# A change to a kernel

A Trainium2 kernel in raw Bass for eight cores. Each change is traced through the code before it is run; then its result is given, and at the end why.

## The inputs

From the reference program:

~~~python
kernel_name = 'mk_flamingo_gated_d1_seqx_r4_c58f4e'
~~~

The reference program's inputs, by name, type and shape, before any split over the cores:

~~~text
x: float32 [4, 1024, 256]
ctx_1024: float32 [4, 77, 256]
mask_BxS2_ff1: float32 [4, 77]
g_xattn: float32 [1]
g_ffn: float32 [1]
L0_xattn_wq: float32 [256, 256]
L0_xattn_wk: float32 [256, 256]
L0_xattn_wv: float32 [256, 256]
L0_xattn_ln_gamma: float32 [256]
L0_xattn_ln_beta: float32 [256]
L0_xattn_dense_w: float32 [256, 256]
L0_xattn_dense_b: float32 [256]
L0_ffn_wqkv: float32 [2, 256, 1536]
L0_ffn_q_scale: float32 [2, 64]
L0_ffn_k_scale: float32 [2, 64]
L0_ffn_wo: float32 [2, 512, 256]
L0_ffn_ln_g: float32 [2, 256]
L0_ffn_ln_b: float32 [2, 256]
L0_ffn_w1: float32 [2, 256, 1364]
L0_ffn_b1: float32 [2, 1364]
L0_ffn_w2: float32 [2, 682, 256]
L0_ffn_b2: float32 [2, 256]
~~~

## The kernel

This version passes the check below. Parts that the changes do not touch are left out, as marked.

~~~python
from contextlib import ExitStack
import numpy as np
import concourse.bass as bass
from concourse import mybir
from concourse.alu_op_type import AluOpType as ALU
ACT = mybir.ActivationFunctionType
AX = mybir.AxisListType
F32 = mybir.dt.float32
BF16 = mybir.dt.bfloat16
F32R = mybir.dt.float32r
P = 128
D = 256
DC = D // P
NB, S = 4, 1024
CTX = 77
LAYERS = 2
EPS5, EPS6 = 1e-5, 1e-6
XH, XD = 16, 16
XHC = P // XD
KVC = P + XHC
ROWS_OF_HEAD = S * XD // D
QT = S // P
H, HD = 8, 64
INNER = H * HD
HP = H // 2
HID = 682
MC = 114
NM = -(-HID // MC)
MW = [MC] * (NM - 1) + [HID - MC * (NM - 1)]
AW = DC * 3 * INNER + HP * D
MASKED = -1e30
NCORES = 8
T = 6
OWN = T - 1
FIRST_OUT = OWN * P
SECOND_AT = S - T * P
XHN = T * P // ROWS_OF_HEAD
GROUPS = ((1, 2), (3, 4, 5))
GMAX = max(len(g) for g in GROUPS)
NG = len(GROUPS)
XG = QT // 2
W1_PIECES = 4
YG = 2
NYG = T // YG
# ... lines 45 to 67 left out
def block_diagonal():
    f = np.arange(P)[:, None] // XD
    c = np.concatenate([np.arange(P) // XD, np.arange(XHC)])[None, :]
    return np.repeat((f == c).astype(np.float32)[:, None, :], DC, 1)
ROW = {"gamma": 0, "beta": D, "dense_b": 2 * D, "gates": 3 * D}
ROW["b2"] = ROW["gates"] + 2
ROW["qk_scale"] = ROW["b2"] + LAYERS * D
ROW_W = ROW["qk_scale"] + LAYERS * 2 * HD
COL = {"q_gamma": 0, "q_beta": DC, "mask": 2 * DC, "halo": 2 * DC + 1, "ln": 2 * DC + 2}
COL["b1"] = COL["ln"] + LAYERS * 2 * DC
COL_W = COL["b1"] + LAYERS * 2 * NM
def program(nc, ctx_in, x_seq, x_own, xw_in, dw, rows_in, cols_in, kv_rows_in, wqkv, wo, w1, w2,
            tables_in, masks_in, blocks_in, ident_in, out):
    ctx = ExitStack()
    with ctx:
# ... lines 83 to 89 left out
        def sem(name):
            return ctx.enter_context(nc.semaphore(name))
        def sems(names):
            return [sem(n) for n in names.split()]
# ... lines 94 to 106 left out
        def attn_views(w):
            return (w[:, 0:DC * 3 * INNER].rearrange("p (c n) -> p c n", c=DC),
                    w[:, DC * 3 * INNER:AW].rearrange("p (c n) -> p c n", c=HP))
        def w1_view(w):
            return w[:, :].rearrange("p (c n) -> p c n", c=DC)
# ... lines 112 to 116 left out
        XW = T * P + 2
# ... lines 118 to 137 left out
        NMAX = GMAX * P
# ... lines 139 to 153 left out
        ps = [ctx.enter_context(nc.psum_tensor(f"ps{i}", [P, 512], F32)) for i in range(8)]
# ... lines 155 to 179 left out
        NORM_TILES = {"lnx": (XG, 2), "lnq": (XG, 2), "lno": (YG, NYG), "lnf": (YG, NYG)}
# ... lines 181 to 202 left out
        halo_normed, ones_set, x1_gated = sems("halo_normed ones_set x1_gated")
        hT_ps, hT_ready, hTlo_ready, v_proj, k_proj, q_proj, v_ready = sems(
            "hT_ps hT_ready hTlo_ready v_proj k_proj q_proj v_ready")
        k_squared, k_summed, k_clipped, k_inverted = sems("k_squared k_summed k_clipped k_inverted")
        q_squared, q_summed, q_clipped, q_inverted = sems("q_squared q_summed q_clipped q_inverted")
        q_prod, khat_ready, k_prod, qT_ps, kT_ps, q_hi, q_lo, k_hi, k_lo = sems(
            "q_prod khat_ready k_prod qT_ps kT_ps q_hi q_lo k_hi k_lo")
        mask_ready, scored, maxed, exped, pT_ps, pTA_ready, pTB_ready, pv_done = sems(
            "mask_ready scored maxed exped pT_ps pTA_ready pTB_ready pv_done")
# ... lines 212 to 218 left out
        HALF_SPLIT = ((0, 0), (0, 1), (1, 0))
        def f32(ap):
            return ap.bitcast(F32)
        def attn_parts():
            return [tuple(w[:, :, i * INNER:(i + 1) * INNER] for w in (wqkv_in, *wqkv_s)) for i in range(3)]\
                + [(wo_in, *wo_s)]
        def kv_before(l, t):
            return t if l == 0 else T + t - 1
        def q_before(l, t):
            return l * OWN + t - 1
        def first_tile(l):
            return 0 if l == 0 else 1
        def row(name, width, at=0, parts=P):
            return rows[0:parts, ROW[name] + at:ROW[name] + at + width]
        def col(name, at=0, width=1, parts=P):
            return cols[0:parts, COL[name] + at:COL[name] + at + width]
        def inputs_ready(l, t):
            return t + 1 if l == 0 else T + OWN * (l - 1) + t
        def k_bank(t):
            return ps[5] if t else ps[0]
        def kT_bank(t):
            return ps[5] if t else ps[2]
        def v_bank(t):
            return ps[6] if t else ps[1]
        def linv_bank(t):
            return ps[4] if t + 1 < T else ps[5]
        def xT_bank(k, i):
            return ps[(0, 6)[k] + i]
        def queries_bank(k, i):
            return ps[(2, 6)[k] + i]
        def xqT_bank(k, i):
            return ps[(0, 2)[k] + i]
        def y_bank(t):
            return ps[(0, 1, 2, 3, 7, 4)[t]][:, 0:D]
        def group_width(g):
            return len(GROUPS[g]) * P
        def hnT_bank(g, c):
            return ps[6][:, c * group_width(g):(c + 1) * group_width(g)] if g == 0 else ps[5 - c][:, 0:group_width(g)]
        def hidden_bank(g, m, part):
            if g == 0:
                return ps[(5, 4, 0, 1, 2, 3)[m]][:, part * group_width(g):(part + 1) * group_width(g)]
            return ps[2 * (m % 2) + part][:, 0:group_width(g)]
        def output_bank(t):
            return ps[{1: 7, 2: 6, 3: 7, 4: 0, 5: 1}[t]][:, 0:D]
        def value_slot(l, t):
            return t if l == 0 else max(t - 1, 0)
        def head_of(a, i):
            return 4 * a + 2 * (i % 2) + i // 2
        def score_of(a, i):
            return ps[2 * a + i // 2][:, i % 2 * D:(i % 2 + 1) * D]
        @block.sync
        def _(sp):
            x_view = x_seq.rearrange("(w p) d -> p w d", p=P)
            sp.dma_start(xq[:, 0:XG, :], x_view[:, 0:XG, :]).then_inc(d_xq[0], 16)
            sp.dma_start(ident[:, :], ident_in).then_inc(d_ctx, 16)
            sp.dma_start(ctx_sb[:, :], ctx_in).then_inc(d_ctx, 16)
            sp.dma_start(xw[:, :, :], xw_in).then_inc(d_xw, 16)
            sp.dma_start(xq[:, XG:QT, :], x_view[:, XG:QT, :]).then_inc(d_xq[1], 16)
            sp.dma_start(cols[:, :], cols_in).then_inc(d_cols, 16)
            sp.dma_start(kv_rows[:, :, :], kv_rows_in.partition_broadcast(CTX)).then_inc(d_rows, 16)
            sp.dma_start(rows[:, :], rows_in.partition_broadcast(P)).then_inc(d_rows, 16)
            sp.dma_start(blocks[:, :, :], blocks_in).then_inc(d_blocks, 16)
            sp.dma_start(dw_sb[:, :, :], dw.rearrange("(c p) n -> p c n", p=P)).then_inc(d_dense, 16)
            sp.dma_start(state[:, :, :], x_own.rearrange("(w p) d -> p w d", p=P)).then_inc(d_own, 16)
            def load_qkv_weights(l):
                sp.dma_start(wqkv_in, wqkv[l].rearrange("(c p) n -> p c n", p=P)).then_inc(d_attn_w, 16)
            def load_output_weights(l):
                sp.dma_start(wo_in, wo[l].rearrange("(c p) n -> p c n", p=P)).then_inc(d_output_w, 16)
            def load_ffn_weights(l):
                sp.dma_start(w1_in, w1[l].rearrange("(c p) n -> p c n", p=P)).then_inc(d_ffn_w, 16)
                sp.dma_start(w2_in[0:MC, 0:NM - 1, :], w2[l][0:MC * (NM - 1), :].rearrange("(m p) n -> p m n", p=MC))\
                  .then_inc(d_ffn_w, 16)
                sp.dma_start(w2_in[0:MW[-1], NM - 1, :], w2[l][MC * (NM - 1):HID, :]).then_inc(d_ffn_w, 16)
            def load_shifted(l, t):
                half = slice(P, D)
                sp.wait_ge(x_attn, q_before(l, t) + 1)
                if l:
                    sp.wait_ge(hn_ready, q_before(l - 1, t) + 1)
                sp.dma_start(shifted[1:P - 1, t, :], state[0:P - 2, t, half]).then_inc(d_shifted[t], 16)
                sp.dma_start(shifted[P - 1:P, t, :], state[P - 2:P - 1, t, half]).then_inc(d_shifted[t], 16)
                sp.dma_start(shifted[0:1, t, :], state[P - 1:P, t - 1, half]).then_inc(d_shifted[t], 16)
            load_qkv_weights(0)
            load_output_weights(0)
            sp.dma_start(tab[:, 0, :, :, :, :], tables_in).then_inc(d_tab, 16)
            load_ffn_weights(0)
            for l in range(LAYERS):
                for t in range(1, T):
                    load_shifted(l, t)
                    if t == T - 3 and l + 1 < LAYERS:
                        sp.wait_ge(q_proj, q_before(l, T - 1) + 1)
                        load_qkv_weights(l + 1)
                if l + 1 < LAYERS:
                    load_output_weights(l + 1)
                    sp.wait_ge(x_ready, T + OWN * (l + 1))
                    load_ffn_weights(l + 1)
            out_view = out.rearrange("(w p) d -> p w d", p=P)
            for t in range(1, T):
                sp.wait_ge(summed_out, t)
                sp.dma_start(out_view[:, t - 1, :], x1[:, t, :]).then_inc(d_out, 16)
            sp.wait_ge(d_out, 16 * OWN)
        @block.gpsimd
        def _(pool):
# ... lines 321 to 325 left out
            def inverse_std(t, k, done):
                pool.wait_ge(ve_done[t], k + 1)
                pool.tensor_tensor(rs_of[t, k][:, :], ve_of[t, k][:, :], minus_half[:, 0:NORM_TILES[t][0]], ALU.pow)\
                    .then_inc(done, 1)
# ... lines 330 to 344 left out
            def split_attn(l, which):
                for i in which:
                    loaded, hi, lo = attn_parts()[i]
                    pool.wait_ge(attn_hi, 4 * l + i + 1)
                    pool.tensor_tensor(lo, loaded, f32(hi), ALU.subtract).then_inc(attn_lo_pool, 1)
# ... lines 350 to 355 left out
            def invert_norms(t, n, half, clipped, inverted):
                c = slice(half * H, half * H + H)
                pool.wait_ge(clipped, n + 1)
                pool.tensor_tensor(rn[:, t % 2, c], ssum[:, c], minus_half[:, 0:H], ALU.pow).then_inc(inverted, 1)
            def invert_k(l, t):
                invert_norms(t, kv_before(l, t), 0, k_clipped, k_inverted)
            def invert_q(l, t):
                invert_norms(t, q_before(l, t), 1, q_clipped, q_inverted)
            def rotate_keys(l, t):
                n = kv_before(l, t)
                pool.wait_ge(khat_ready, n + 1)
                pool.wait_ge(kT_ps, n)
                src = khat[:, :].rearrange("p (h d) -> p h d", h=H)
                pool.tensor_tensor(rot[:, 1, 0, :].rearrange("p (h d) -> p h d", h=H), src,
                                   tab[:, l, t:t + 1, 1, 0, :].to_broadcast((P, H, HD)), ALU.mult)
                dst = rot[:, 1, 1, :].rearrange("p (h a e) -> p h a e", h=H, a=2)
                src = khat[:, :].rearrange("p (h a e) -> p h a e", h=H, a=2)
                for a in range(2):
                    ins = pool.tensor_tensor(
                        dst[:, :, 1 - a, :], src[:, :, a, :],
                        tab[:, l, t:t + 1, 1, 1, a * 32:a * 32 + 32].to_broadcast((P, H, 32)), ALU.mult)
                ins.then_inc(k_prod, 1)
            def split_w1(l, piece, pieces):
                width = DC * 2 * HID // pieces
                part = slice(piece * width, (piece + 1) * width)
                pool.wait_ge(d_ffn_w, (l + 1) * 16 * 3)
                pool.tensor_tensor(w1_hi[:, part], w1_flat[:, part], ones[:, 0:1].to_broadcast((P, width)), ALU.mult)\
                    .then_inc(w1_rounded, 1)
                pool.wait_ge(w1_rounded, l * pieces + piece + 1)
                pool.tensor_tensor(w1_lo[:, part], w1_flat[:, part], f32(w1_hi[:, part]), ALU.subtract)\
                    .then_inc(w1_split, 1)
            def split_w2(l):
                parts = ((slice(0, MC), slice(0, NM - 1)), (slice(0, MW[-1]), slice(NM - 1, NM)))
                for r, m in parts:
                    width = (m.stop - m.start) * D
                    pool.tensor_tensor(w2_s[0][r, m, :].rearrange("p m n -> p (m n)"),
                                       w2_in[r, m, :].rearrange("p m n -> p (m n)"),
                                       ones[r, 0:1].to_broadcast((r.stop, width)), ALU.mult).then_inc(w2_rounded, 1)
                for i, (r, m) in enumerate(parts):
                    pool.wait_ge(w2_rounded, 2 * l + i + 1)
                    pool.tensor_tensor(w2_s[1][r, m, :], w2_in[r, m, :], f32(w2_s[0][r, m, :]),
                                       ALU.subtract).then_inc(w2_split, 1)
            def group_rstd(l, g):
                n = len(GROUPS[g])
                pool.wait_ge(ffn_var, l * NG + g + 1)
                pool.tensor_tensor(frs[:, 0:n], fve[:, 0:n], minus_half[:, 0:n], ALU.pow).then_inc(ffn_rstd, 1)
            def split_hnT(l, g):
                pool.wait_ge(hnT_hi, (l * NG + g) * DC + 1)
                pool.tensor_tensor(hnTl[:, 0, 0:group_width(g)], hnT[:, 0, 0:group_width(g)],
                                   f32(hnTh[:, 0, 0:group_width(g)]), ALU.subtract).then_inc(hnT_lo0, 1)
            def add_b2(l, g):
                for t in GROUPS[g]:
                    pool.wait_ge(hn_ready, q_before(l, t) + 1)
                    if t + 1 < T:
                        pool.wait_ge(d_shifted[t + 1], (l + 1) * 48)
                    pool.tensor_tensor(state[:, t, :], state[:, t, :], row("b2", D, l * D), ALU.add).then_inc(b2_added, 1)
            def split_hid(l, g):
                width = len(GROUPS[g]) * P
                for m in range(NM):
                    pool.wait_ge(hid_hi, (l * NG + g) * NM + m + 1)
                    pool.tensor_tensor(hidl[0:MW[m], m, 0:width], hid[0:MW[m], m, 0:width],
                                       f32(hidh[0:MW[m], m, 0:width]), ALU.subtract).then_inc(hid_lo, 1)
            invert_k(0, 0)
            rstd_and_shift("lnf", 2)
            invert_k(0, 1)
            split_attn(0, (3,))
            pool.wait_ge(ones_set, 1)
            pool.wait_ge(tab_ready, LAYERS)
            for l in range(LAYERS):
                for t in range(1, T):
                    if t == T - 1:
                        group_rstd(l, 0)
                    if t > 1 or l:
                        invert_k(l, t)
                    rotate_keys(l, t)
                    invert_q(l, t)
                    if l and t == 1:
                        split_attn(l, (3,))
                    if t in (2, 3):
                        split_w1(l, 2 * t - 4, W1_PIECES)
                        split_w1(l, 2 * t - 3, W1_PIECES)
                    if t == 4:
                        split_w2(l)
                split_hnT(l, 0)
                add_b2(l, 0)
                split_hid(l, 0)
                group_rstd(l, 1)
                split_hnT(l, 1)
                if l + 1 < LAYERS:
                    split_attn(l + 1, (2,))
                    split_hid(l, 1)
                    add_b2(l, 1)
                else:
                    add_b2(l, 1)
                    split_hid(l, 1)
        @block.scalar
        def _(act):
            act.wait_ge(ctxT_ps, 1)
            act.activation(ctxT[:, :, 0:CTX], ps[5][:, 0:D].rearrange("p (c t) -> p c t", c=DC)[:, :, 0:CTX],
                           ACT.Copy).then_inc(ctxT_ready, 1)
            def normalise(t, k, src, dst):
                for j in range(NORM_TILES[t][0]):
                    act.wait_ge(rs_done[t], k + 1)
                    act.activation(dst(j), src(j), ACT.Identity, bias=nm_of[t, k][:, j:j + 1],
                                   scale=rs_of[t, k][:, j:j + 1]).then_inc(normed[t], 1)
# ... lines 461 to 466 left out
            def q_in(k):
                normalise("lnq", k, lambda j: queries_bank(k, j // 2)[:, (j % 2) * D:(j % 2 + 1) * D], lambda j: qn[:, j, :])
# ... lines 469 to 511 left out
            def copy_hT(l, t):
                act.wait_ge(hT_ps, kv_before(l, t) + 1)
                act.activation(xT[:, 0, :, 1 + t * P:1 + (t + 1) * P], ps[6][:, 0:D].rearrange("p (c t) -> p c t", c=DC),
                               ACT.Copy).then_inc(hT_ready, 1)
            def square_k(l, t):
                n = kv_before(l, t)
                act.wait_ge(k_summed, n)
                act.wait_ge(k_proj, n + 1)
                act.activation(sq[:, 0, :], k_bank(t)[:, :], ACT.Square).then_inc(k_squared, 1)
            def square_q(l, t):
# ... lines 522 to 524 left out
                act.activation(sq[:, 1, :], ps[4][:, :], ACT.Square).then_inc(q_squared, 1)
            def copy_v(l, t):
                act.wait_ge(v_proj, kv_before(l, t) + 1)
                act.activation(values[:, value_slot(l, t), :], v_bank(t)[:, :], ACT.Copy).then_inc(v_ready, 1)
            def round_q(l, t):
                act.wait_ge(qT_ps, q_before(l, t) + 1)
                act.activation(qS[:, 0, :, :], ps[4][:, :].rearrange("p (h t) -> p h t", h=HP), ACT.Copy).then_inc(q_hi, 1)
            def round_k(l, t):
                act.wait_ge(kT_ps, kv_before(l, t) + 1)
                act.activation(kH[:, :, t, :], kT_bank(t)[:, :].rearrange("p (h t) -> p h t", h=HP), ACT.Copy)\
                   .then_inc(k_hi, 1)
            def exps(l, t, a):
                n = q_before(l, t)
                for i in range(4):
                    h = head_of(a, i)
                    act.wait_ge(maxed, 8 * n + 4 * a + i + 1)
                    act.activation(probs[:, a, i, :], probs[:, a, i, :], ACT.Exp, scale=-1.0,
                                   bias=minus_max[:, t % 2, h:h + 1], accum_out=lsum[:, t % 2, h:h + 1]).then_inc(exped, 1)
            def copy_pT(l, t, a):
                n = q_before(l, t)
                act.wait_ge(pT_ps, 2 * n + a + 1)
                act.wait_ge(pv_done, 2 * n)
                for i in range(2):
                    ins = act.activation(pT[:, a, 2 * i:2 * i + 2, :, :],
                                         ps[2 * a + i][:, :].rearrange("p (h b q) -> p h b q", h=2, b=2), ACT.Copy)
                ins.then_inc((pTA_ready, pTB_ready)[a], 1)
            def copy_o(l, t):
                n = q_before(l, t)
                act.wait_ge(pv_done, 2 * n + 2)
                act.wait_ge(on_ready, n)
                act.activation(oraw[:, :, :], ps[7][:, :].rearrange("p (h t) -> p h t", h=HP), ACT.Copy).then_inc(o_copied, 1)
            def step(l, t):
                if t > 1:
                    copy_o(l, t - 1)
                exps(l, t, 0)
                square_k(l, t + 1)
                exps(l, t, 1)
                copy_pT(l, t, 0)
                copy_pT(l, t, 1)
                square_q(l, t + 1)
                if t + 2 < T:
                    copy_hT(l, t + 2)
                round_q(l, t + 1)
                round_k(l, t + 1)
                if t + 2 < T:
                    copy_v(l, t + 2)
            def copy_hnT(l, g):
                act.wait_ge(expanded, (l * NG + g) * 2 * NM)
                for c in range(DC):
                    act.wait_ge(hnT_ps, (l * NG + g) * DC + (DC if g == 0 else c + 1))
                    act.activation(hnT[:, c, 0:group_width(g)], hnT_bank(g, c), ACT.Identity,
                                   bias=col("ln", l * 2 * DC + DC + c), scale=col("ln", l * 2 * DC + c)).then_inc(hnT_ready, 1)
            def gelu(l, g, m):
                act.wait_ge(expanded, (l * NG + g) * 2 * NM + 2 * m + (2 if g == 0 else 1))
                act.wait_ge(hid_ready, (l * NG + g) * NM + (m - 1 if m else 0))
                act.activation(gel[0:MW[m], m % 2, 0:group_width(g)], hidden_bank(g, m, 0)[0:MW[m]], ACT.Gelu,
                               bias=col("b1", l * 2 * NM + NM + m, parts=MW[m])).then_inc(gelu_ready, 1)
            act.preload_act_table_set("natural_log_exp_and_others")
            inner_input(0)
            copy_hT(0, 0)
            copy_hT(0, 1)
            act.wait_ge(y_centred, T)
            square_k(0, 0)
            inner_input(1)
            for l in range(LAYERS):
                if l:
                    act.preload_act_table_set("natural_log_exp_and_others")
                square_k(l, 1)
                if l == 0:
                    inner_input(2)
                    copy_v(l, 0)
                copy_v(l, 1)
                if l == 0:
                    round_k(l, 0)
                square_q(l, 1)
                if l == 0:
                    copy_hT(l, 2)
                round_q(l, 1)
                round_k(l, 1)
                copy_v(l, 2)
                for t in range(1, T - 1):
                    step(l, t)
                copy_o(l, T - 2)
                copy_hnT(l, 0)
                exps(l, T - 1, 0)
                exps(l, T - 1, 1)
                copy_pT(l, T - 1, 0)
                copy_pT(l, T - 1, 1)
                act.preload_act_table_set("gelu_and_others")
                act.wait_ge(pv_done, 2 * q_before(l, T - 1) + 1)
                gelu(l, 0, 0)
                copy_o(l, T - 1)
                for m in range(1, NM):
                    gelu(l, 0, m)
                if l + 1 < LAYERS:
                    round_attn(l + 1)
                copy_hnT(l, 1)
                for m in range(NM):
                    gelu(l, 1, m)
                    if l + 1 < LAYERS:
                        if m == 2:
                            copy_hT(l + 1, 1)
                        if m == 3:
                            round_output(l + 1)
                        if m == 4:
                            copy_hT(l + 1, 2)
        @block.tensor
        def _(pe):
# ... lines 633 to 709 left out
            transposes_q(1)
            key_values()
            pe.wait_ge(key_values_ready, 1)
            attend(0)
            attend(1)
            transposes_att()
            dense()
            def transpose_h(l, t, after, count):
                pe.wait_ge(x_ready, inputs_ready(l, t))
                if count:
                    pe.wait_ge(after, count)
                for c in range(DC):
                    mm = pe.transpose(ps[6][:, c * P:(c + 1) * P], state[:, t, c * P:(c + 1) * P], ident[:, :])
                mm.then_inc(hT_ps, 1)
            def project(l, t, i, bank, done):
                pe.wait_ge(hTlo_ready, kv_before(l, t) + 1)
                for c in range(DC):
                    at = t * P + 1 - c
                    for n, (a, b) in enumerate(HALF_SPLIT):
                        mm = pe.matmul(bank[:, :], xT[:, a, c, at:at + P], wqkv_s[b][:, c, i * INNER:(i + 1) * INNER],
                                       start=(c == n == 0), stop=(c == DC - 1 and n == 2))
                mm.then_inc(done, 1)
            def project_q(l, t):
                project(l, t, 0, ps[4], q_proj)
            def project_k(l, t):
                project(l, t, 1, k_bank(t), k_proj)
            def project_v(l, t):
                project(l, t, 2, v_bank(t), v_proj)
            def transpose_rotated(l, i, bank, done):
                for hp in range(HP):
                    for a in range(2):
                        mm = pe.matmul(bank[:, hp * P:(hp + 1) * P], rot[:, i, a, hp * P:(hp + 1) * P],
                                       ident[:, :], start=(a == 0), stop=(a == 1), is_transpose=True)
                mm.then_inc(done, 1)
            def transpose_q(l, t):
                pe.wait_ge(q_prod, q_before(l, t) + 1)
                pe.wait_ge(q_squared, q_before(l, t) + 1)
                transpose_rotated(l, 0, ps[4], qT_ps)
            def transpose_k(l, t):
                pe.wait_ge(k_prod, kv_before(l, t) + 1)
                transpose_rotated(l, 1, kT_bank(t), kT_ps)
            def score(l, t, a):
                n = q_before(l, t)
                pe.wait_ge((pTA_ready, pTB_ready)[a], n)
                if a == 0:
                    pe.wait_ge(q_hi, n + 1)
                    pe.wait_ge(q_lo, n + 1)
                    pe.wait_ge(k_hi, kv_before(l, t) + 1)
                    pe.wait_ge(k_lo, kv_before(l, t) + 1)
                for j in range(2):
                    for part, (b, keys) in enumerate(((0, kH), (1, kH), (0, kL))):
                        for i in range(2):
                            own = slice(HD * i, HD * i + HD)
                            mm = pe.matmul(score_of(a, 2 * i + j), qS[own, b, 2 * a + j, :],
                                           keys[own, 2 * a + j, t - 1:t + 1, :], start=(part == 0), stop=(part == 2))
                            if j == 1 and part == 2:
                                mm.then_inc(scored, 1)
# ... lines 767 to 775 left out
            def weigh(l, t, a):
                n = q_before(l, t)
                pe.wait_ge((pTA_ready, pTB_ready)[a], n + 1)
                pe.wait_ge(o_copied, n)
                if a == 0:
                    pe.wait_ge(v_ready, kv_before(l, t) + 1)
                for j in range(2):
                    hp = 2 * a + j
                    for b in range(2):
                        for half in range(2):
                            h = 2 * hp + half
                            mm = pe.matmul(ps[7][half * HD:(half + 1) * HD, hp * P:(hp + 1) * P],
                                           values[:, value_slot(l, t - 1 + b), h * HD:(h + 1) * HD],
                                           pT[:, a, 2 * half + j, b, :], start=(b == 0), stop=(b == 1))
                mm.then_inc(pv_done, 1)
            def spread_linv(l, t):
                pe.wait_ge(linv_wide_ready, q_before(l, t) + 1)
                for hp in range(HP):
                    mm = pe.transpose(linv_bank(t)[:, hp * P:(hp + 1) * P],
                                      linv_wide[:, hp * P:(hp + 1) * P], ident[:, :])
                mm.then_inc(linv_spread, 1)
            def project_out(l, t):
                pe.wait_ge(attn_lo_pool, 4 + 2 * l)
                pe.wait_ge(oTlo_ready, q_before(l, t) + 1)
                for hp in range(HP):
                    for n, (a, b) in enumerate(HALF_SPLIT):
                        mm = pe.matmul(ps[6][:, 0:D], oT[:, a, hp, :], wo_s[b][:, hp, :],
                                       start=(hp == n == 0), stop=(hp == HP - 1 and n == 2))
                mm.then_inc(wo_done, 1)
            def step(l, t):
                if t > 1:
                    pe.wait_ge(q_hi, q_before(l, t) + 1)
                    pe.wait_ge(q_lo, q_before(l, t) + 1)
                    spread_linv(l, t - 1)
                score(l, t, 0)
                score(l, t, 1)
                project_k(l, t + 1)
                if t > 1:
                    pe.wait_ge(on_ready, q_before(l, t - 1) + 1)
                project_q(l, t + 1)
                transpose_p(l, t, 0)
                transpose_p(l, t, 1)
                if t > 1:
                    pe.wait_ge(v_ready, kv_before(l, t + 1) + 1)
                    project_out(l, t - 1)
                weigh(l, t, 0)
                if t + 2 < T:
                    if t > 1:
                        transpose_h(l, t + 2, x_attn, q_before(l, t))
                    else:
                        transpose_h(l, t + 2, v_ready, kv_before(l, t + 1) + 1)
                transpose_q(l, t + 1)
                transpose_k(l, t + 1)
                weigh(l, t, 1)
                if t + 2 < T:
                    project_v(l, t + 2)
            def transpose_hn(l, g):
                if g:
                    pe.wait_ge(hid_ready, (l * NG + g - 1) * NM + 2)
                for c in range(DC):
                    for j, t in enumerate(GROUPS[g]):
                        pe.wait_ge(hn_ready, q_before(l, t) + 1)
                        mm = pe.transpose(hnT_bank(g, c)[:, j * P:(j + 1) * P], hn[:, j, c * P:(c + 1) * P], ident[:, :])
                    mm.then_inc(hnT_ps, 1)
            def expand(l, g, m):
                base = l * NG + g
                if g:
                    pe.wait_ge(hid_ready, base * NM + (m - 1 if m else 0))
                for part, off in ((0, HID), (1, 0)):
                    bank = hidden_bank(g, m, part)
                    for c in range(DC):
                        pe.wait_ge((hnT_lo0, hnT_lo1)[c], base + 1)
                        w = slice(off + m * MC, off + m * MC + MW[m])
                        for n, (i, j) in enumerate(HALF_SPLIT):
                            mm = pe.matmul(bank[0:MW[m]], w1_s[i][:, c, w], (hnTh, hnTl)[j][:, c, 0:group_width(g)],
                                           start=(c == n == 0), stop=(c == DC - 1 and n == 2))
                    mm.then_inc(expanded, 1)
            def contract(l, g, j):
                t = GROUPS[g][j]
                for m in range(NM):
                    pe.wait_ge(hid_lo, (l * NG + g) * NM + m + 1)
                    for k, (a, b) in enumerate(HALF_SPLIT):
                        mm = pe.matmul(output_bank(t), (hidh, hidl)[a][0:MW[m], m, j * P:(j + 1) * P],
                                       w2_s[b][0:MW[m], m, :], start=(m == k == 0), stop=(m == NM - 1 and k == 2))
                mm.then_inc(contracted, 1)
            transpose_h(0, 0, None, 0)
            transpose_h(0, 1, hTlo_ready, 1)
            pe.wait_ge(attn_lo_pool, 3)
            project_k(0, 0)
            project_k(0, 1)
            pe.wait_ge(y_centred, T)
            project_q(0, 1)
            project_v(0, 0)
            project_v(0, 1)
            transpose_k(0, 0)
            transpose_h(0, 2, v_ready, kv_before(0, 1) + 1)
            transpose_q(0, 1)
            transpose_k(0, 1)
            project_v(0, 2)
            for l in range(LAYERS):
                for t in range(1, T - 1):
                    step(l, t)
                t = T - 1
                pe.wait_ge(x_attn, q_before(l, t - 1))
                transpose_hn(l, 0)
                pe.wait_ge(q_hi, q_before(l, t) + 1)
                pe.wait_ge(q_lo, q_before(l, t) + 1)
                spread_linv(l, t - 1)
                score(l, t, 0)
                score(l, t, 1)
                pe.wait_ge(w1_split, (l + 1) * W1_PIECES)
                expand(l, 0, 0)
                transpose_p(l, t, 0)
                pe.wait_ge(on_ready, q_before(l, t - 1) + 1)
                expand(l, 0, 1)
                transpose_p(l, t, 1)
                project_out(l, t - 1)
                weigh(l, t, 0)
                weigh(l, t, 1)
                expand(l, 0, 2)
                pe.wait_ge(hid_ready, l * NG * NM + 1)
                spread_linv(l, t)
                expand(l, 0, 3)
                pe.wait_ge(x_attn, q_before(l, t))
                project_out(l, t)
                expand(l, 0, 4)
                expand(l, 0, 5)
                pe.wait_ge(w2_split, (l + 1) * 2)
                contract(l, 0, 0)
                transpose_hn(l, 1)
                pe.wait_ge(x_attn, q_before(l, t) + 1)
                contract(l, 0, 1)
                more = l + 1 < LAYERS
                for m in range(NM):
                    expand(l, 1, m)
                    if more and m == 2:
                        transpose_h(l + 1, 1, x_ready, inputs_ready(l + 1, 2))
                    if more and m == 4:
                        transpose_h(l + 1, 2, hTlo_ready, kv_before(l + 1, 1) + 1)
                if more:
                    pe.wait_ge(attn_lo, 2 * (l + 1))
                    pe.wait_ge(attn_lo_pool, 4 + 2 * l + 1)
                    project_k(l + 1, 1)
                    project_q(l + 1, 1)
                pe.wait_ge(*((x_ready, inputs_ready(l + 1, 1)) if more else (summed_out, 1)))
                contract(l, 1, 0)
                if more:
                    pe.wait_ge(hTlo_ready, kv_before(l + 1, 2) + 1)
                    project_v(l + 1, 1)
                contract(l, 1, 1)
                if more:
                    transpose_q(l + 1, 1)
                    transpose_k(l + 1, 1)
                contract(l, 1, 2)
                if more:
                    pe.wait_ge(v_ready, kv_before(l + 1, 1) + 1)
                    project_v(l + 1, 2)
                    pe.wait_ge(x_ready, inputs_ready(l + 1, T - 1))
        @block.vector
        def _(dve):
            dve.memset(ones[:, :], 1.0).then_inc(ones_set, 1)
            dve.memset(vp[:, :, P:KVC], 1.0).then_inc(vp_ones, 1)
            def stats(t, k, src, eps):
                n = NORM_TILES[t][0]
                for j in range(n):
                    dve.bn_stats(st_of[t, k][:, j, :], src(j)).then_inc(st_done[t], 1)
                dve.wait_ge(st_done[t], n * (k + 1))
                for j in range(n):
                    dve.bn_aggr(mv_of[t, k][:, j, :], st_of[t, k][:, j, :]).then_inc(mv_done[t], 1)
                dve.wait_ge(mv_done[t], n * (k + 1))
                dve.tensor_scalar(nm_of[t, k][:, :], mv_of[t, k][:, :, 0], -1.0, None, ALU.mult)
                dve.tensor_scalar(ve_of[t, k][:, :], mv_of[t, k][:, :, 1], eps, None, ALU.add).then_inc(ve_done[t], 1)
            def x_stats(k):
                dve.wait_ge(d_xq[k], 16)
                stats("lnx", k, lambda j: xq[:, XG * k + j, :], EPS5)
            def q_stats(k):
                dve.wait_ge(queries_ps, 2 * k + 2)
                stats("lnq", k, lambda j: queries_bank(k, j // 2)[:, (j % 2) * D:(j % 2 + 1) * D], EPS6)
            def context_stats():
                dve.wait_ge(ctx_projected, 1)
                for i in range(2):
                    dve.bn_stats(cst[:, i, :], ps[4][0:CTX, i * D:(i + 1) * D]).then_inc(ctx_stats, 1)
# ... lines 958 to 994 left out
                def heads(j):
                    return ps[4 + j][:, 0:DC * KVC].rearrange("p (c n) -> p c n", c=DC)
# ... lines 997 to 1013 left out
            def y_stats(k):
                dve.wait_ge(dense_done, (k + 1) * YG)
                stats("lno", k, lambda j: y_bank(k * YG + j), EPS6)
# ... lines 1017 to 1056 left out
            def split_hT(l, t):
                n = kv_before(l, t)
                dve.wait_ge(hT_ready, n + 1)
                part = slice(1 + t * P, 1 + (t + 1) * P)
                dve.tensor_tensor(xT[:, 1, :, part], ps[6][:, 0:D].rearrange("p (c t) -> p c t", c=DC),
                                  f32(xT[:, 0, :, part]), ALU.subtract).then_inc(hTlo_ready, 1)
            def split_oT(l, t):
                n = q_before(l, t)
                dve.wait_ge(on_ready, n + 1)
                dve.tensor_copy(oT[:, 0, :, :], onorm[:, :, :]).then_inc(oT_ready, 1)
                dve.wait_ge(oT_ready, n + 1)
                dve.tensor_tensor(oT[:, 1, :, :], onorm[:, :, :], f32(oT[:, 0, :, :]), ALU.subtract).then_inc(oTlo_ready, 1)
            def sum_squares(l, n, half, squared, summed, clipped):
# ... lines 1070 to 1075 left out
                dve.tensor_scalar(ssum[:, c], ssum[:, c], 1e-24, (1.0, 1.0 / 64.0)[half], ALU.max, ALU.mult)\
                   .then_inc(clipped, 1)
            def sum_k(l, t):
                sum_squares(l, kv_before(l, t), 0, k_squared, k_summed, k_clipped)
            def sum_q(l, t):
                sum_squares(l, q_before(l, t), 1, q_squared, q_summed, q_clipped)
            def rotate(l, t, i, src, done):
# ... lines 1083 to 1090 left out
                ins.then_inc(done, 1)
            def rotate_queries(l, t):
                n = q_before(l, t)
                dve.wait_ge(q_proj, n + 1)
                dve.wait_ge(qT_ps, n)
                rotate(l, t, 0, ps[4][:, :], q_prod)
            def rotate_halo_keys():
                dve.wait_ge(khat_ready, 1)
                rotate(0, 0, 1, khat[:, :], k_prod)
            def normalise_keys(l, t):
                n = kv_before(l, t)
                dve.wait_ge(k_inverted, n + 1)
                dve.wait_ge(k_prod, n)
                dve.tensor_tensor(khat[:, :].rearrange("p (h d) -> p h d", h=H),
                                  k_bank(t)[:, :].rearrange("p (h d) -> p h d", h=H),
                                  rn[:, t % 2, 0:H].unsqueeze(2).to_broadcast((P, H, HD)), ALU.mult).then_inc(khat_ready, 1)
            def split_q(l, t):
                dve.wait_ge(q_hi, q_before(l, t) + 1)
                dve.tensor_tensor(qS[:, 1, :, :], ps[4][:, :].rearrange("p (h t) -> p h t", h=HP), f32(qS[:, 0, :, :]),
                                  ALU.subtract).then_inc(q_lo, 1)
            def split_k(l, t):
                dve.wait_ge(k_hi, kv_before(l, t) + 1)
                dve.tensor_tensor(kL[:, :, t, :], kT_bank(t)[:, :].rearrange("p (h t) -> p h t", h=HP), f32(kH[:, :, t, :]),
                                  ALU.subtract).then_inc(k_lo, 1)
            def row_max(l, t, a):
                n = q_before(l, t)
                dve.wait_ge(q_inverted, n + 1)
                dve.wait_ge(mask_ready, 1)
                mask = mask_sb[:, min(t - 1, 1), :, :].rearrange("p b k -> p (b k)")
                for i in range(4):
                    h = head_of(a, i)
                    dve.wait_ge(scored, 4 * n + 2 * a + i // 2 + 1)
                    dve.tensor_tensor_reduce(out=probs[:, a, i, :], in0=score_of(a, i), in1=mask,
                                             scale=rn[:, t % 2, H + h:H + h + 1], scalar=-MASKED, op0=ALU.add, op1=ALU.min,
                                             accum_out=minus_max[:, t % 2, h:h + 1]).then_inc(maxed, 1)
            def add_to_state(l, t):
                dve.wait_ge(wo_done, q_before(l, t) + 1)
                dve.tensor_tensor(state[:, t, :], ps[6][:, 0:D], state[:, t, :], ALU.add).then_inc(x_attn, 1)
            def invert_sums(l, t):
                n = q_before(l, t)
                dve.wait_ge(exped, 8 * n + 8)
                dve.reciprocal(linv[:, :], lsum[:, t % 2, :]).then_inc(linv_ready, 1)
                dve.wait_ge(linv_ready, n + 1)
                dve.wait_ge(linv_spread, n)
                dve.tensor_copy(linv_wide[:, :].rearrange("p (h d) -> p h d", h=H),
                                linv[:, :].unsqueeze(2).to_broadcast((P, H, HD))).then_inc(linv_wide_ready, 1)
            def normalise_o(l, t):
                n = q_before(l, t)
                dve.wait_ge(linv_spread, n + 1)
                dve.wait_ge(o_copied, n + 1)
                dve.tensor_tensor(onorm[:, :, :], oraw[:, :, :],
                                  linv_bank(t)[:, :].rearrange("p (h t) -> p h t", h=HP), ALU.mult).then_inc(on_ready, 1)
            def tile_stats(l, g, which):
                dve.wait_ge(ffn_rstd, l * NG + g)
                for j in which:
                    t = GROUPS[g][j]
                    dve.wait_ge(x_attn, q_before(l, t) + 1)
                    dve.bn_stats(fst[:, j, 0, :], state[:, t, 0:P]).then_inc(ffn_stats, 1)
                    dve.wait_ge(d_shifted[t], (l + 1) * 48)
                    dve.bn_stats(fst[:, j, 1, :], shifted[:, t, :]).then_inc(ffn_stats, 1)
            def group_var(l, g):
                n, before = len(GROUPS[g]), q_before(l, GROUPS[g][0])
                dve.wait_ge(ffn_stats, 2 * (before + n))
                for j in range(n):
                    dve.bn_aggr(fmv[:, j, :], fst[:, j, :, :]).then_inc(ffn_moments, 1)
                dve.wait_ge(ffn_moments, before + n)
                dve.tensor_scalar(fve[:, 0:n], fmv[:, 0:n, 1], EPS5, None, ALU.add).then_inc(ffn_var, 1)
            def group_apply(l, g):
                base = l * NG + g
                dve.wait_ge(ffn_rstd, base + 1)
                dve.wait_ge(hnT_ps, base * DC)
                for j, t in enumerate(GROUPS[g]):
                    dve.tensor_scalar(hn[:, j, 0:P], state[:, t, 0:P], fmv[:, j, 0:1], frs[:, j:j + 1],
                                      ALU.subtract, ALU.mult)
                    dve.tensor_scalar(hn[:, j, P:D], shifted[:, t, :], fmv[:, j, 0:1], frs[:, j:j + 1],
                                      ALU.subtract, ALU.mult).then_inc(hn_ready, 1)
            def step(l, t):
                row_max(l, t, 0)
                if t > 1:
                    normalise_o(l, t - 1)
                row_max(l, t, 1)
                if t == T - 2:
                    tile_stats(l, 0, (0, 1))
                    group_var(l, 0)
                sum_k(l, t + 1)
                if t > 1:
                    split_oT(l, t - 1)
                normalise_keys(l, t + 1)
                rotate_queries(l, t + 1)
                if t > 1:
                    add_to_state(l, t - 1)
                sum_q(l, t + 1)
                if t == T - 2:
                    group_apply(l, 0)
                if t + 2 < T:
                    split_hT(l, t + 2)
                invert_sums(l, t)
                split_q(l, t + 1)
                split_k(l, t + 1)
            def round_hnT(l, g):
                width = len(GROUPS[g]) * P
                for c in range(DC):
                    dve.wait_ge(hnT_ready, (l * NG + g) * DC + c + 1)
                    dve.tensor_copy(hnTh[:, c, 0:width], hnT[:, c, 0:width]).then_inc(hnT_hi, 1)
                dve.wait_ge(hnT_hi, (l * NG + g + 1) * DC)
                dve.tensor_tensor(hnTl[:, 1, 0:width], hnT[:, 1, 0:width], f32(hnTh[:, 1, 0:width]), ALU.subtract)\
                   .then_inc(hnT_lo1, 1)
            def gate(l, g, m):
                base, width = l * NG + g, group_width(g)
                dve.wait_ge(gelu_ready, base * NM + m + 1)
                dve.wait_ge(expanded, base * 2 * NM + 2 * m + 2)
                dve.wait_ge(contracted, q_before(l, GROUPS[g][0]))
                dve.scalar_tensor_tensor(out=hid[0:MW[m], m, 0:width], in0=hidden_bank(g, m, 1)[0:MW[m]],
                                         scalar=col("b1", l * 2 * NM + m, parts=MW[m]), in1=gel[0:MW[m], m % 2, 0:width],
                                         op0=ALU.add, op1=ALU.mult).then_inc(hid_ready, 1)
                dve.wait_ge(hid_ready, base * NM + m + 1)
                dve.tensor_copy(hidh[0:MW[m], m, 0:width], hid[0:MW[m], m, 0:width]).then_inc(hid_hi, 1)
            def add_output(l, t):
                n = q_before(l, t)
                if l + 1 < LAYERS:
                    dve.wait_ge(b2_added, n + 1)
                    dve.wait_ge(contracted, n + 1)
                    dve.tensor_tensor(state[:, t, :], output_bank(t), state[:, t, :], ALU.add).then_inc(x_ready, 1)
                else:
                    dve.wait_ge(x1_gated, t)
# ... lines 1216 to 1222 left out
            def split_attn(l, i):
                loaded, hi, lo = attn_parts()[i]
                dve.wait_ge(attn_hi, 4 * l + i + 1)
                dve.tensor_tensor(lo, loaded, f32(hi), ALU.subtract).then_inc(attn_lo, 1)
# ... lines 1227 to 1231 left out
            y_stats(2)
            dve.wait_ge(column_zeroed, 1)
            split_hT(0, 0)
            residual(1)
            split_hT(0, 1)
            centre(2)
            sum_k(0, 0)
            residual(2)
            normalise_keys(0, 0)
            sum_k(0, 1)
            rotate_halo_keys()
            normalise_keys(0, 1)
            rotate_queries(0, 1)
            split_k(0, 0)
            sum_q(0, 1)
            split_hT(0, 2)
            split_q(0, 1)
            split_k(0, 1)
            for l in range(LAYERS):
                last = l + 1 == LAYERS
                for t in range(1, T - 1):
                    step(l, t)
                t = T - 1
                round_hnT(l, 0)
                row_max(l, t, 0)
                normalise_o(l, t - 1)
                row_max(l, t, 1)
                split_oT(l, t - 1)
                add_to_state(l, t - 1)
                invert_sums(l, t)
                gate(l, 0, 0)
                normalise_o(l, t)
                split_oT(l, t)
                gate(l, 0, 1)
                gate(l, 0, 2)
                add_to_state(l, t)
                tile_stats(l, 1, (0, 1))
                gate(l, 0, 3)
                gate(l, 0, 4)
                gate(l, 0, 5)
                tile_stats(l, 1, (2,))
                group_var(l, 1)
                group_apply(l, 1)
                if last:
                    for t in GROUPS[0]:
                        gate_state(l, t)
                round_hnT(l, 1)
                for t in GROUPS[0]:
                    add_output(l, t)
                if not last:
                    split_attn(l + 1, 0)
                    split_attn(l + 1, 1)
                for m in range(NM):
# ... lines 1285 to 1296 left out
                else:
                    sum_k(l + 1, 1)
                    normalise_keys(l + 1, 1)
                    rotate_queries(l + 1, 1)
                    sum_q(l + 1, 1)
                    add_output(l, 3)
# ... lines 1303 to 1306 left out
def kernel(x, ctx_1024, mask_BxS2_ff1, g_xattn, g_ffn, L0_xattn_wq, L0_xattn_wk, L0_xattn_wv, L0_xattn_ln_gamma,
# ... lines 1308 to 1331 left out
        def by_head(a):
            parts = a.reshape(a.shape[:-1] + (XH, XD))
            return np.concatenate([parts[..., h, :] for h in heads], -1)
# ... lines 1335 to 1350 left out
    args = [nc.dram_tensor(n, in_maps[0][n].shape, mybir.dt.from_np(in_maps[0][n].dtype), kind="ExternalInput").ap()
            for n in names]
    out = nc.dram_tensor("out", (OWN * P, D), F32, kind="ExternalOutput").ap()
# ... lines 1354 to 1358 left out
~~~

## The check

Each version is built for the chip and then run in the instruction-level simulator with its race detector on. The run must end, and the outputs must be finite and agree with the reference within bounds. A version can fail by a data race, a semaphore race, a deadlock, NaN or inf, wrong values, a read of memory that it has not written, or a refusal by the build. The simulator fills memory that was never written with NaN and refuses most reads of bytes that still belong to an earlier tile.

## Change 1, to the kernel above

~~~diff
--- before.py
+++ after.py
@@ -428,11 +428,12 @@
                     if t > 1 or l:
                         invert_k(l, t)
                     rotate_keys(l, t)
+                    if t in (2, 3):
+                        split_w1(l, 2 * t - 4, W1_PIECES)
                     invert_q(l, t)
                     if l and t == 1:
                         split_attn(l, (3,))
                     if t in (2, 3):
-                        split_w1(l, 2 * t - 4, W1_PIECES)
                         split_w1(l, 2 * t - 3, W1_PIECES)
                     if t == 4:
                         split_w2(l)
@@ -554,10 +555,8 @@
                 act.wait_ge(on_ready, n)
                 act.activation(oraw[:, :, :], ps[7][:, :].rearrange("p (h t) -> p h t", h=HP), ACT.Copy).then_inc(o_copied, 1)
             def step(l, t):
-                if t > 1:
-                    copy_o(l, t - 1)
                 exps(l, t, 0)
-                square_k(l, t + 1)
+                copy_v(l, t + 1)
                 exps(l, t, 1)
                 copy_pT(l, t, 0)
                 copy_pT(l, t, 1)
@@ -566,8 +565,9 @@
                     copy_hT(l, t + 2)
                 round_q(l, t + 1)
                 round_k(l, t + 1)
+                copy_o(l, t)
                 if t + 2 < T:
-                    copy_v(l, t + 2)
+                    square_k(l, t + 2)
             def copy_hnT(l, g):
                 act.wait_ge(expanded, (l * NG + g) * 2 * NM)
                 for c in range(DC):
@@ -601,10 +601,9 @@
                     copy_hT(l, 2)
                 round_q(l, 1)
                 round_k(l, 1)
-                copy_v(l, 2)
+                square_k(l, 2)
                 for t in range(1, T - 1):
                     step(l, t)
-                copy_o(l, T - 2)
                 copy_hnT(l, 0)
                 exps(l, T - 1, 0)
                 exps(l, T - 1, 1)
@@ -732,6 +731,9 @@
             def project_q(l, t):
                 project(l, t, 0, ps[4], q_proj)
             def project_k(l, t):
+                if t > 1 or l:
+                    pe.wait_ge(k_hi, kv_before(l, t))
+                    pe.wait_ge(k_lo, kv_before(l, t))
                 project(l, t, 1, k_bank(t), k_proj)
             def project_v(l, t):
                 project(l, t, 2, v_bank(t), v_proj)
@@ -803,13 +805,9 @@
                                        start=(hp == n == 0), stop=(hp == HP - 1 and n == 2))
                 mm.then_inc(wo_done, 1)
             def step(l, t):
-                if t > 1:
-                    pe.wait_ge(q_hi, q_before(l, t) + 1)
-                    pe.wait_ge(q_lo, q_before(l, t) + 1)
-                    spread_linv(l, t - 1)
                 score(l, t, 0)
                 score(l, t, 1)
-                project_k(l, t + 1)
+                project_v(l, t + 1)
                 if t > 1:
                     pe.wait_ge(on_ready, q_before(l, t - 1) + 1)
                 project_q(l, t + 1)
@@ -819,16 +817,19 @@
                     pe.wait_ge(v_ready, kv_before(l, t + 1) + 1)
                     project_out(l, t - 1)
                 weigh(l, t, 0)
+                transpose_q(l, t + 1)
                 if t + 2 < T:
                     if t > 1:
                         transpose_h(l, t + 2, x_attn, q_before(l, t))
                     else:
                         transpose_h(l, t + 2, v_ready, kv_before(l, t + 1) + 1)
-                transpose_q(l, t + 1)
                 transpose_k(l, t + 1)
                 weigh(l, t, 1)
+                pe.wait_ge(q_hi, q_before(l, t + 1) + 1)
+                pe.wait_ge(q_lo, q_before(l, t + 1) + 1)
+                spread_linv(l, t)
                 if t + 2 < T:
-                    project_v(l, t + 2)
+                    project_k(l, t + 2)
             def transpose_hn(l, g):
                 if g:
                     pe.wait_ge(hid_ready, (l * NG + g - 1) * NM + 2)
@@ -871,16 +872,13 @@
             transpose_h(0, 2, v_ready, kv_before(0, 1) + 1)
             transpose_q(0, 1)
             transpose_k(0, 1)
-            project_v(0, 2)
+            project_k(0, 2)
             for l in range(LAYERS):
                 for t in range(1, T - 1):
                     step(l, t)
                 t = T - 1
                 pe.wait_ge(x_attn, q_before(l, t - 1))
                 transpose_hn(l, 0)
-                pe.wait_ge(q_hi, q_before(l, t) + 1)
-                pe.wait_ge(q_lo, q_before(l, t) + 1)
-                spread_linv(l, t - 1)
                 score(l, t, 0)
                 score(l, t, 1)
                 pe.wait_ge(w1_split, (l + 1) * W1_PIECES)
@@ -928,8 +926,7 @@
                     transpose_k(l + 1, 1)
                 contract(l, 1, 2)
                 if more:
-                    pe.wait_ge(v_ready, kv_before(l + 1, 1) + 1)
-                    project_v(l + 1, 2)
+                    project_k(l + 1, 2)
                     pe.wait_ge(x_ready, inputs_ready(l + 1, T - 1))
         @block.vector
         def _(dve):
@@ -1165,28 +1162,26 @@
                     dve.tensor_scalar(hn[:, j, P:D], shifted[:, t, :], fmv[:, j, 0:1], frs[:, j:j + 1],
                                       ALU.subtract, ALU.mult).then_inc(hn_ready, 1)
             def step(l, t):
+                sum_k(l, t + 1)
                 row_max(l, t, 0)
+                normalise_keys(l, t + 1)
+                row_max(l, t, 1)
+                rotate_queries(l, t + 1)
                 if t > 1:
-                    normalise_o(l, t - 1)
-                row_max(l, t, 1)
+                    add_to_state(l, t - 1)
                 if t == T - 2:
                     tile_stats(l, 0, (0, 1))
                     group_var(l, 0)
-                sum_k(l, t + 1)
-                if t > 1:
-                    split_oT(l, t - 1)
-                normalise_keys(l, t + 1)
-                rotate_queries(l, t + 1)
-                if t > 1:
-                    add_to_state(l, t - 1)
+                invert_sums(l, t)
                 sum_q(l, t + 1)
                 if t == T - 2:
                     group_apply(l, 0)
                 if t + 2 < T:
                     split_hT(l, t + 2)
-                invert_sums(l, t)
                 split_q(l, t + 1)
                 split_k(l, t + 1)
+                normalise_o(l, t)
+                split_oT(l, t)
             def round_hnT(l, g):
                 width = len(GROUPS[g]) * P
                 for c in range(DC):
@@ -1254,9 +1249,7 @@
                 t = T - 1
                 round_hnT(l, 0)
                 row_max(l, t, 0)
-                normalise_o(l, t - 1)
                 row_max(l, t, 1)
-                split_oT(l, t - 1)
                 add_to_state(l, t - 1)
                 invert_sums(l, t)
                 gate(l, 0, 0)
~~~

### Trace

1. Hunks in order.
 - Pool loop: the first `split_w1` piece of t = 2, 3 moves ahead of `invert_q` (`w1_rounded`, `w1_split`, `q_inverted`).
 - Act `step`: `copy_o` goes from the head (tile t-1) to near the end (tile t). `copy_v(l, t + 1)` replaces the mid-step `square_k`, and `square_k(l, t + 2)` ends the step (ps6, ps7, `sq`, `oraw`).
 - Act main: `square_k(l, 2)` replaces `copy_v(l, 2)`; the trailing `copy_o(l, T - 2)` goes.
 - PE `project_k`: new waits on `k_hi`, `k_lo` for t > 1 or l > 0 (ps5).
 - PE `step`: `spread_linv(l, t)` moves to the tail, `project_v(l, t + 1)` and `project_k(l, t + 2)` swap places, and `transpose_q` precedes `transpose_h` (ps4, ps5, ps6).
 - PE main: `project_k(0, 2)` and `project_k(l + 1, 2)` replace `project_v`; a `v_ready` wait and the late `spread_linv` go.
 - DVE `step`: reordered. `sum_k` is first, `normalise_keys` sits between the two `row_max` calls, `add_to_state` precedes `tile_stats`/`group_var`, and `normalise_o`/`split_oT` of tile t end the step.
 - DVE main: the late `normalise_o`/`split_oT` of tile t-1 go.

2. Pool move. Can `split_w1` ahead of `invert_q(0, 2)` starve anything? It waits `d_ffn_w` ≥ 48, from loads that SP issues before its layer loop, and its own `w1_rounded`. Neither depends on DVE progress. `row_max(0, 2, 0)` merely sees `q_inverted` later. Closed.

3. ps5 in the prologue and step (0,1). `project_k(0, 2)` now waits `k_hi` ≥ 2 and `k_lo` ≥ 2, since `kv_before(0, 2)` = 2. Act posts the second in `round_k(0, 1)`, DVE in `split_k(0, 1)`; both precede their loops. The kT data of tile 1 in ps5 has therefore been read by both engines. `square_k(0, 2)` then waits `k_summed` ≥ 2 and `k_proj` ≥ 3, and both arrive. DVE step 1 begins with `sum_k(0, 2)`, which that square feeds. At the tail, `project_k(0, 3)` waits for 3 and 3, posted by `round_k(0, 2)` and `split_k(0, 2)`, neither of which needs `project_k(0, 3)`.

4. ps6. In step (0,1) `project_v(0, 2)` needs `hTlo_ready` ≥ 3, so `split_hT(0, 2)` has read the bank. `transpose_h(0, 3)` waits `v_ready` ≥ 3, from `copy_v(0, 2)` after `exps(0, 1, 0)` on Act. In step 2, `project_out(0, 1)` waits `v_ready` ≥ 4, and `transpose_h(0, 4)` waits `x_attn` ≥ 1. In layer 1 the explicit wait before tile 2's V projection is gone. `project_k(1, 2)` waits `k_hi` ≥ 7, posted by `round_k(1, 1)`, which Act runs after `copy_v(1, 1)`. The Trainium skill's PSUM page states that the ScalarE queue is strict FIFO, which carries the order.

5. ps4, ps7 and the output chain. `spread_linv(0, 1)` writes ps4 after `q_hi` ≥ 2 and `q_lo` ≥ 2, so the transposed queries of tile 2 have been read. `project_q(0, 3)` waits `on_ready` ≥ 1, posted by `normalise_o(0, 1)` at the end of DVE step 1. `copy_o(0, 1)` waits `pv_done` ≥ 2, and `weigh(0, 2, 0)` waits `o_copied` ≥ 1. `split_oT(0, 2)` overwrites `oT` only after `add_to_state(0, 1)` in the same step waited `wo_done` ≥ 1. No unordered pair appears.

6. Can steps 1 to 3 finish? In step 1, `transpose_q(0, 2)` needs `q_prod` 2 (DVE, after its second `row_max`) and `q_squared` 2 (Act, after `copy_pT`). The copies need `pT_ps`, posted earlier on PE. Then `transpose_h(0, 3)` feeds `copy_hT`, and `round_q`, `round_k`, `split_q`, `split_k` follow. `invert_sums(0, 1)` needs `exped` ≥ 8, `spread_linv` follows it, then `normalise_o`. In step 2, `add_to_state(0, 1)` before `invert_sums` needs `wo_done` 1; PE reaches that through `exped`, `oTlo_ready` and `v_ready` 4, all available. `normalise_keys(0, 3)` needs `k_inverted` ≥ 4, from Pool's t = 3 trip, whose first action is `invert_k(0, 3)`. Step 3 with Pool's t = 4 trip has the same form. `sum_squares`, `rotate`, `square_q` and `transpose_p` are partly left out, so their hidden lines are not judged.

7. Step t = 4 on DVE is the boundary case, because `if t == T - 2` adds `tile_stats` and `group_var`. Its new order is:
 - `sum_k(0, 5)`, then `row_max(0, 4, 0)`
 - `normalise_keys(0, 5)`
 - `row_max(0, 4, 1)`, `rotate_queries(0, 5)`, `add_to_state(0, 3)`
 - `tile_stats(0, 0, (0, 1))`, `group_var(0, 0)`

 `normalise_keys(0, 5)` opens with `dve.wait_ge(k_inverted, n + 1)`, with n = `kv_before(0, 5)` = 5, so it needs 6. The posts are `invert_k(0, 0)`, `invert_k(0, 1)` and the trips t = 2, 3, 4: five in all. The sixth is Pool's `invert_k(0, 5)`.

8. What precedes that post on Pool? The t = 5 trip starts with `if t == T - 1: group_rstd(l, 0)`, and only then `invert_k(l, t)`. `group_rstd(0, 0)` executes `pool.wait_ge(ffn_var, l * NG + g + 1)`, which is ≥ 1. `ffn_var` is incremented only in `group_var`, and its first call is `group_var(0, 0)` in DVE step 4, behind `normalise_keys(0, 5)`. Does the wait hold later Pool work? `invert_k` follows it in the same Pool stream, so its pow is not issued until the wait passes.

9. The cycle: DVE waits `k_inverted` ≥ 6, held by Pool. Pool waits `ffn_var` ≥ 1, held by DVE. Could another engine supply either? `k_inverted` is passed only to `invert_norms` by `invert_k`, and `ffn_var` only appears in `group_var`, so no. The old order ran `group_var` before `sum_k` and `normalise_keys`, so Pool's order was compatible there. The diff leaves the `group_rstd` line in place. The stall needs no particular timing.

10. Remaining place, the tail: PE's `transpose_hn(0, 0)` needs `hn_ready` from `group_apply(0, 0)`, also behind the blocked DVE wait. It adds nothing new.

11. Weighing: the bank and buffer checks in steps 3 to 5 show no race before layer 0, t = 4, and semaphore counts there are unambiguous. The wait cycle of steps 7 to 9 holds on every schedule. The forecast is a deadlock in layer 0, step 4, between VectorE at `normalise_keys(0, 5)` and Pool at `group_rstd(0, 0)`.

Verdict before the run: it deadlocks (chance of passing: 2 in 100).

### Result

The version deadlocked.

~~~text
DeadlockException: Deadlock detected!
simulate(): machine quiescent with 15 timeline(s) still parked — deadlock:
  Core 0: PL waits for DVE, DVE waits for PL.
  Core 0: PL is stuck at I-381 (TensorTensor, kernel.py:401): ffn_var (Sem232) is 0 and must be >= 1. DVE I-4065 (TensorScalarPtr, kernel.py:1154) would add 1, but comes 23 instructions after I-4033, where DVE is stuck; 3 more instructions would add to it.
  Core 0: DVE is stuck at I-4033 (EventSemaphore, just before kernel.py:1101): k_inverted (Sem199) is 5 and must be >= 6. PL I-383 (TensorTensor, kernel.py:359) would add 1, but comes 1 instruction after I-381, where PL is stuck; 5 more instructions would add to it.
  Core 0: PE is stuck at I-1919 (EventSemaphore, just before kernel.py:776): maxed (Sem215) is 28 and must be >= 30. DVE I-4753 (ISA, kernel.py:1120) would add 1, but comes 4 instructions after
~~~

## Trying a fix

Steps 7 to 9 found it: PL I-381 is `group_rstd(0, 0)`, with `ffn_var` 0 of 1, and DVE I-4033 precedes `normalise_keys(0, 5)`, with `k_inverted` 5 of 6. Pool must run `invert_k` and `rotate_keys` before `group_rstd`, in both layers; the new VectorE order can then stay.

~~~diff
--- before.py
+++ after.py
@@ -424,9 +424,9 @@
             for l in range(LAYERS):
                 for t in range(1, T):
-                    if t == T - 1:
-                        group_rstd(l, 0)
                     if t > 1 or l:
                         invert_k(l, t)
                     rotate_keys(l, t)
+                    if t == T - 1:
+                        group_rstd(l, 0)
                     if t in (2, 3):
                         split_w1(l, 2 * t - 4, W1_PIECES)
~~~

`invert_k(0, 5)` needs only `sum_k(0, 5)`, and `rotate_keys(0, 5)` needs `khat_ready` 6 and `kT_ps` 5, all posted without `group_var`. `group_rstd` still precedes `invert_q`, whose input comes after `group_var` and before `group_apply` on VectorE. Counts and buffers stay the same. The remaining risk is a fault hidden behind the stall, in the last tile, at the layer change or in left-out lines; the printed waits there appear ordered. Chance of passing: 86 in 100.

The patched version passed the check.

The run confirms that the new VectorE order completes in both layers once Pool runs `invert_k` and `rotate_keys` before `group_rstd`; the patched version was not run on a chip. The patch cures the fault and keeps the whole change. It gives up only Pool's earlier place for `group_rstd`, which in the last trip now also follows the key rotation. The one edited line order serves both layers. The text before the run asks for too much where it says that `rotate_keys` must come first as well: the cycle runs through `k_inverted` alone, and by the printed waits VectorE reaches `group_var` without the `k_prod` post of `rotate_keys(0, 5)`. Moving `group_rstd` just behind `invert_k` would therefore also break the cycle (not run).

## Why change 1 failed

The rule comes from the code's waits, with the Trainium skill's PSUM page on strict FIFO queues for VectorE and GpSimd: a wait at the head of one stream cannot be bypassed by a post behind it in the same stream. Before the change, `group_var` preceded `sum_k` and `normalise_keys` in step t = 4, so Pool's order fitted. A chip would hang too (not run).

The trace in hindsight. Steps 7 to 9 decided it: the listed order, the count of posts against the count needed, and `group_rstd` ahead of `invert_k` in Pool's t = 5 trip.

One clause of step 9 is too wide: `ffn_var` does not appear only in `group_var`, since `group_rstd` waits on it. Only the post is confined to `group_var`, which is all the step needs.

Step 6 left the hidden lines of `sum_squares`, `rotate`, `square_q` and `transpose_p` unjudged and said so. The result settles that doubt for steps 1 to 3, since VectorE reached step 4. The bank orders in steps 3 to 5 that lie past the stall, such as layer 1's `project_k(1, 2)`, did not run in the failing version; the patched version ran them in the simulator without a report.

To carry over. When a reordering on one engine moves a wait ahead of a post, list what the engine that answers the wait must pass first in its own stream, including the special branches of the boundary trip, such as `if t == T - 1`.
